# A change to a kernel

A Trainium2 kernel in raw Bass. Each change is traced through the code before it is run; then its result is given, and at the end why.

## The inputs

From the reference program:

~~~python
kernel_name = 'mk_adj_preln_d2_adj_r2_48e021'
~~~

The reference program's inputs, by name, type and shape:

~~~text
x: float32 [16, 512, 384]
adj: bool [16, 512, 512]
L0_gnn_Wq: float32 [384, 384]
L0_gnn_bq: float32 [384]
L0_gnn_Wk: float32 [384, 384]
L0_gnn_bk: float32 [384]
L0_gnn_Wv: float32 [384, 384]
L0_gnn_bv: float32 [384]
L0_gnn_Wf: float32 [384, 384]
L0_gnn_bf: float32 [384]
L1_gnn_W: float32 [12, 384, 32]
L1_gnn_b: float32 [32]
L1_gnn_w_src: float32 [12, 32, 1]
L1_gnn_w_dst: float32 [12, 32, 1]
L1_gnn_H_w: float32 [384, 384]
L1_gnn_H_b: float32 [384]
~~~

## The kernel

This version passes the check below. Parts that the changes do not touch are left out, as marked.

~~~python
from contextlib import ExitStack
import numpy as np
import concourse.bass as bass
from concourse import mybir
F32 = mybir.dt.float32
F32R = mybir.dt.float32r
BF16 = mybir.dt.bfloat16
U8 = mybir.dt.uint8
ALU = mybir.AluOpType
ACT = mybir.ActivationFunctionType
AX_X = mybir.AxisListType.X
START = 1
B, N, D = 16, 512, 384
P = 128
TT = N // P
FC = D // P
NH0, DH0 = 6, 64
NPAIR = NH0 // 2
NH1, DH1 = 12, 32
HG = P // DH1
NG = NH1 // HG
STEPS = NG * TT
EPS = 1e-5
NEG = 9000000000000000.0
SCALE = 1.0 / DH0 ** 0.5
LEAKY = 0.2
# ... lines 27 to 43 stand in the diff
    for _p in range(NPAIR):
        for _i in range(2):
            HOME["turn", _p, _t, _i] = _i
            HOME["s", _p, _t, _i] = 2 + 2 * ((_t + _p // 2) % 2) + _i
AHEAD = {"norm1": 2, "k": 2, "q": 1, "v": 1, "turn": 1, "s": 1}
# ... lines 49 to 52 left out
def both(name, p, t):
    return [(name, p, t, 0), (name, p, t, 1)]
def attention_order():
    order = []
    for p in range(NPAIR):
        for c in range(TT):
            order += both("turn", p, c)
            for tile in S_AFTER.get((p, c), ()):
                order += both("s", *tile)
            order += [("norm1", t) for t in NORM_AFTER.get((p, c), ())]
# ... lines 63 to 65 left out
            order += [("k", KEY_BEHIND[p])]
    return order
# ... lines 68 to 76 stand in the diff
TURN = LAYER2 + attention_order()
def ahead(name):
    return AHEAD.get(name[0], 0)
FIRST = [(0, x) for x in START_UP] + [(ahead(x) - 1, x) for x in attention_order()]
def place(g, *name):
    bank = HOME[name]
    first = [x for x in FIRST if HOME[x[1]] == bank]
    turn = [x for x in TURN if HOME[x] == bank]
    at = g - ahead(name)
# ... lines 86 to 96 left out
def build(nc, x, adj, wq, wk, wv, wf, w1, hw, bc, bf, hb, wsd, ident, pick_in, out):
    with ExitStack() as ctx:
        def sb(name, shape, dt=F32):
            return ctx.enter_context(nc.sbuf_tensor(name, shape, dt))
# ... lines 101 to 106 left out
        ident_f = sb("ident_f", [P, P])
# ... lines 108 to 112 left out
        x_in = sb("x_in", [P, TT, D])
# ... lines 114 to 116 left out
        hn = sb("hn", [P, TT, D])
        mask = sb("mask", [P, TT, N], BF16)
        adjT = sb("adjT", [P, TT, N], BF16)
        hT_hi = [sb("hT1_hi", [P, FC, N], F32R), sb("hT2_hi", [P, FC, N], F32R)]
        hT_lo = [sb("hT1_lo", [P, FC, N], F32R), sb("hT2_lo", [P, FC, N], F32R)]
# ... lines 122 to 132 left out
        v_tok = sb("v_tok", [P, TT, D])
        fin_g = sb("fin_g", [P, D])
        nmax = sb("nmax", [P, NPAIR, TT, 2])
        rsum = sb("rsum", [P, NPAIR, TT, 2])
        rinv = sb("rinv", [P, NPAIR, TT, 2])
        r_rows = sb("r_rows", [P, N], F32R)
        uq_rows = sb("uq_rows", [ROWS, N])
        dstat = sb("dstat", [ROWS, 4])
# ... lines 141 to 147 stand in the diff
            n = int(np.prod(shape))
# ... lines 149 to 155 stand in the diff
        pT_half = [view(4 * k, 2 * TT, 2, DH0) for k in range(2)]
        probs = [view(26 + 8 * i, TT, N) for i in range(4)]
        th = view(0, FC, N)
        numT = view(0, NG, N)
        denT = view(6, N)
        gate = view(8, TT, D)
        h_tok = view(14, TT, D)
        fin_q = view(14, TT, D)
        fin_f = view(20, TT, D)
# ... lines 165 to 170 left out
        feat = view(42, FC, N)
# ... lines 172 to 197 left out
        hi_ready = [sem("hi_ready0"), sem("hi_ready1")]
        xn_ready = sem("xn_ready")
        hn_ready = sem("hn_ready")
# ... lines 201 to 232 left out
        rden_ready = sem("rden_ready")
# ... lines 234 to 244 left out
        def bank_of(g, *name):
            return shared[HOME[name]]
        def mark_full(ins, g, *name):
            ins.then_inc(filled_sem[HOME[name]], 1)
        def mark_drained(ins, g, *name):
            ins.then_inc(drained_sem[HOME[name]], 1)
        def filled(eng, g, *name):
            bank, before = place(g, *name)
            eng.wait_ge(filled_sem[bank], before + 1)
        def drained(eng, g, *name):
            bank, before = place(g, *name)
            eng.wait_ge(drained_sem[bank], START + before + 1)
        def bank_free(eng, g, *name):
            bank, before = place(g, *name)
            eng.wait_ge(drained_sem[bank], START + before)
        def prime(eng, *sems):
            for s in sems:
                eng.sem_inc(s, START)
        def settle(eng):
# ... lines 264 to 269 stand in the diff
            def load_weights(*which):
                for n in which:
                    sp.dma_start(stage[n], w_dram[n].rearrange("(c p) n -> p c n", p=P)).then_inc(weight_in[n], 16)
            def load_x(b):
                sp.dma_start(x_in[:], x[b].rearrange("(t p) d -> p t d", p=P)).then_inc(x_loaded, 16)
# ... lines 275 to 278 left out
            def next_x(b):
                sp.wait_ge(hi_ready[0], (b + 1) * TT)
# ... lines 281 to 320 left out
        def _(pool):
# ... lines 322 to 324 left out
            nc.gpsimd.memset(u_den[:], 0.0).then_inc(pool_setup, 1)
            pool.wait_ge(pool_setup, 3)
            def make_mask(g, t):
# ... lines 328 to 330 left out
                ins = nc.gpsimd.tensor_scalar(mask[:, t], adj_u8[:, t], -NEG, NEG, ALU.mult, ALU.add)
                if t == TT - 1:
                    ins.then_inc(mask_ready, 1)
            def normalise(g, p, t):
                pool.wait_ge(rinv_ready, (g * NPAIR + p) * TT + t + 1)
                settle(pool)
                for i in range(2):
                    pr = probs[p % 2 * 2 + i][:, t]
                    nc.gpsimd.tensor_scalar(pr, pr, rinv[:, p, t, i:i + 1], 1.0,
                                            ALU.mult, ALU.mult).then_inc(probs_ready, 1)
# ... lines 341 to 346 left out
            def norm1(g):
                for t in range(TT):
                    pool.wait_ge(shift_ready[0], g * TT + t + 1)
                    settle(pool)
                    nc.gpsimd.tensor_scalar(x_in[:, t], x_in[:, t], rstd[:, 0, t:t + 1], shift[:, 0, t:t + 1],
                                            ALU.mult, ALU.add).then_inc(xn_ready, 1)
            def make_gate(b, t):
                pool.wait_ge(tanh_ready, b * TT + t + 1)
                settle(pool)
                nc.gpsimd.tensor_scalar(gate[:, t], gate[:, t], 0.5, 0.5, ALU.mult, ALU.add).then_inc(gate_ready, 1)
# ... lines 357 to 363 stand in the diff
            def last_edge(b, n):
                pool.wait_ge(max_ready, b * STEPS + n + 1)
                if n >= 3:
                    pool.wait_ge(agg_done, b * STEPS + n - 2)
                nc.gpsimd.tensor_tensor(edge_at(n, HG - 1), t_ring[:, n % 2], adjT[:, n % TT],
                                        ALU.mult).then_inc(last_edge_ready, 1)
            def add_out(b, t):
# ... lines 371 to 373 left out
                nc.gpsimd.tensor_tensor(fin_g[:], fin_q[:, t], gate[:, t], ALU.mult).then_inc(gated, 1)
# ... lines 375 to 393 left out
            def layer2(b, more, more2):
                root(b, 1)
                pool.wait_ge(hn_ready, (b + 1) * TT)
                for t in range(TT):
                    nc.gpsimd.tensor_tensor(xres[:, t], xres[:, t], hn[:, t], ALU.add).then_inc(resid_ready, 1)
# ... lines 399 to 403 left out
                for t in range(TT):
                    nc.gpsimd.tensor_scalar(hn[:, t], hn[:, t], 1.0, 1.0, ALU.add, ALU.mult).then_inc(h2p_ready, 1)
# ... lines 406 to 440 left out
        def _(act):
            prime(act, num_drained)
            def weight_high(n):
                act.wait_ge(weight_in[n], 16)
                nc.scalar.activation(w_hi[n][:], stage[n], ACT.Copy,
                                     scale=-SCALE if n == "wq" else 1.0).then_inc(split_hi, 1)
            def norm2(b, t):
# ... lines 448 to 459 stand in the diff
                nc.scalar.activation(qk_hi[:, w, p], bank_of(g, name, p)[:], ACT.Identity,
                                     bias=bias_c[:, w * NPAIR + p:w * NPAIR + p + 1]).then_inc(qk_high[name], 1)
            def value(g, t):
                filled(act, g, "v", t)
                mark_drained(nc.scalar.activation(v_tok[:, t], bank_of(g, "v", t)[:, 0:D], ACT.Copy), g, "v", t)
            def exps(g, p, t):
                for i in range(2):
                    n = tile_no(p, t, i)
                    drained(act, g, "s", p, t, i)
# ... lines 469 to 477 left out
            def pT_copy(b, p, c):
                filled(act, b, "turn", p, c, 1)
                mark_drained(nc.scalar.activation(
# ... lines 481 to 486 left out
            def adj_copy(b, c):
                filled(act, b, "adj", c)
                act.wait_ge(edge_ready, START + b * STEPS * (HG - 1))
                act.wait_ge(last_edge_ready, START + b * STEPS)
                mark_drained(nc.scalar.activation(adjT[:, c], bank_of(b, "adj", c)[:, 0:N // 2].bitcast(BF16),
                                                  ACT.Relu, scale=-1.0, bias=1.0), b, "adj", c)
            def elu(b, t):
                act.wait_ge(pos_ready, b * TT + t + 1)
                nc.scalar.activation(fin_f[:, t], fin_f[:, t], ACT.Exp).then_inc(elu_exp, 1)
            def tanh_gate(b, t):
                drained(act, b, "gate", t)
# ... lines 498 to 504 stand in the diff
                nc.scalar.activation(t_ring[:, n % 2], score[HG - 1][:], ACT.Relu, bias=nqT[:, c, h:h + 1]
                                     ).then_inc(relu_ready, 1)
                act.wait_ge(relu_ready, b * STEPS + n + 1)
                nc.scalar.activation(t_ring[:, n % 2], t_ring[:, n % 2], ACT.Identity,
                                     bias=uqT[:, c, DROW + h:DROW + h + 1]).then_inc(max_ready, 1)
            def sums_copy(b, g):
                act.wait_ge(agg_done, b * STEPS + (g + 1) * TT)
                if g == 1:
                    mark_drained(nc.scalar.activation(numT[:, g], bank_of(b, "num", 1)[:], ACT.Copy), b, "num", 1)
                else:
                    nc.scalar.activation(numT[:, g], acc[0][:], ACT.Copy).then_inc(num_drained, 1)
            def attention(g, more, fin):
# ... lines 517 to 520 left out
                exps(g, 1, 3)
                if fin:
# ... lines 523 to 530 stand in the diff
                    elu(g - 1, 1)
                exps(g, 2, 1)
# ... lines 533 to 536 left out
                exps(g, 2, 3)
                if fin:
# ... lines 539 to 546 stand in the diff
                pT_copy(g, 2, 0)
                ctx_high(g, 1)
# ... lines 549 to 558 left out
            def layer2(b, more):
                norm2(b, 0)
                norm2(b, 1)
                adj_copy(b, 0)
                adj_copy(b, 1)
                norm2(b, 2)
# ... lines 565 to 574 stand in the diff
                for c in range(FC):
                    filled(act, b, "feat", c)
                    ps = bank_of(b, "feat", c)
                    nc.scalar.activation(th[:, c], ps[:], ACT.Tanh).then_inc(th_ready, 1)
                    mark_drained(nc.scalar.activation(feat[:, c], ps[:], ACT.Identity,
                                                      bias=bias_c[:, 3 * NPAIR:3 * NPAIR + 1]), b, "feat", c)
                act.wait_ge(logits_b_full, b + 1)
                nc.scalar.activation(rows_b, acc[1][64:64 + ROWS], ACT.Copy).then_inc(logits_b_ready, 1)
# ... lines 583 to 590 stand in the diff
                                     scale=LEAKY - 1.0).then_inc(rows_ready, 1)
                act.wait_ge(logits_used, b + 1)
                nc.scalar.activation(r_full, x_rows, ACT.Exp, scale=1.0 - LEAKY)
                nc.scalar.activation(r_rows[0:NH1], x_rows, ACT.Exp, scale=1.0 - LEAKY).then_inc(rows_ready, 1)
                tanh_gate(b, 0)
# ... lines 596 to 624 stand in the diff
                for name in "kq":
                    qk_hi_copy(0, p, name)
            for t in range(TT):
                value(0, t)
# ... lines 629 to 644 left out
        def _(dve):
            prime(dve, diff_ready, edge_ready, *drained_sem)
            nc.vector.memset(r_rows[:].bitcast(F32), 0.0)
            def weight_low(n):
                i = names.index(n)
                dve.wait_ge(split_hi, i + 1)
                nc.vector.scalar_tensor_tensor(out=w_lo[n][:], in0=stage[n], scalar=-SCALE if n == "wq" else 1.0,
                                               in1=w_hi[n][:].bitcast(F32), op0=ALU.mult,
                                               op1=ALU.subtract).then_inc(split, 1)
            def tile_stats(g, k, t):
                nc.vector.bn_stats(stats[:, k, t], (xres if k else x_in)[:, t]).then_inc(stat_ready[k], 1)
            def mean(g, k, t):
                dve.wait_ge(stat_ready[k], g * TT + t + 1)
                settle(dve)
# ... lines 659 to 663 left out
            def shifts(g, k, t):
                dve.wait_ge(rstd_ready[k], g * TT + t + 1)
# ... lines 666 to 678 stand in the diff
                mark_drained(nc.vector.scalar_tensor_tensor(
                    out=qk_lo[:, w, p], in0=bank_of(g, name, p)[:],
                    scalar=bias_c[:, w * NPAIR + p:w * NPAIR + p + 1], in1=qk_hi[:, w, p].bitcast(F32),
                    op0=ALU.add, op1=ALU.subtract), g, name, p)
            def maxima(g, p, t):
                for i in range(2):
                    n = tile_no(p, t, i)
                    filled(dve, g, "s", p, t, i)
                    if n >= NSM:
                        dve.wait_ge(exp_ready, g * NS + n - NSM + 1)
                    else:
                        dve.wait_ge(exp_ready, g * NS)
                    settle(dve)
                    mark_drained(nc.vector.tensor_tensor_reduce(
                        sm[:, n % NSM], bank_of(g, "s", p, t, i)[:], mask[:, t], 1.0, 3.0e38,
                        ALU.add, ALU.min, nmax[:, p, t, i:i + 1]), g, "s", p, t, i)
            def inverse(g, p, t):
                dve.wait_ge(exp_ready, g * NS + tile_no(p, t, 1) + 1)
                nc.vector.reciprocal(rinv[:, p, t], rsum[:, p, t]).then_inc(rinv_ready, 1)
            def pT_copy(b, p, c):
                filled(dve, b, "turn", p, c, 0)
                mark_drained(nc.vector.tensor_copy(
                    pT_half[c % 2][:, :, 0], bank_of(b, "turn", p, c, 0).rearrange("p (a n) -> p a n", n=DH0)),
                    b, "turn", p, c, 0)
            def ctx_low(b, p):
                dve.wait_ge(ctx_high_ready, b * NPAIR + p + 1)
                nc.vector.scalar_tensor_tensor(out=ctx_lo[:, p], in0=acc[p % 2][:],
                                               scalar=bias_c[:, 2 * NPAIR + p:2 * NPAIR + p + 1],
                                               in1=ctx_hi[:, p].bitcast(F32),
                                               op0=ALU.add, op1=ALU.subtract).then_inc(ctx_ready, 1)
            def residual(b, t):
# ... lines 710 to 712 left out
                mark_drained(nc.vector.tensor_tensor(xres[:, t], bank_of(b, "out", t)[:, 0:D], xb[:, t], ALU.add),
                             b, "out", t)
            def gate_sum(b, t):
# ... lines 716 to 718 left out
                mark_drained(nc.vector.tensor_tensor(gate[:, t], bank_of(b, "gate", t)[:, 0:D], bias_h[:], ALU.add),
                             b, "gate", t)
            def edges(b, n):
                g, c = n // TT, n % TT
                for j in range(HG - 1):
                    if c == 0:
# ... lines 725 to 747 stand in the diff
                dve.wait_ge(elu_exp, b * TT + t + 1)
                nc.vector.scalar_tensor_tensor(out=fin_q[:, t], in0=fin_f[:, t], scalar=1.0,
                                               in1=fin_q[:, t], op0=ALU.min, op1=ALU.add).then_inc(diff_ready, 1)
            def norm1(g):
# ... lines 752 to 755 left out
            def attention(g, more, fin):
# ... lines 757 to 762 left out
                maxima(g, 1, 3)
                if fin:
# ... lines 765 to 768 left out
                inverse(g, 1, 2)
                if fin:
# ... lines 771 to 778 stand in the diff
                    positive(g - 1, 1)
                maxima(g, 2, 1)
                pT_copy(g, 1, 0)
                inverse(g, 2, 0)
                if fin:
                    difference(g - 1, 1)
                maxima(g, 2, 2)
# ... lines 786 to 788 left out
                maxima(g, 2, 3)
                inverse(g, 2, 2)
                if fin:
                    positive(g - 1, 2)
                pT_copy(g, 1, 2)
                inverse(g, 2, 3)
# ... lines 795 to 804 stand in the diff
                if more:
                    qk_low(g + 1, 0, "k")
# ... lines 807 to 817 left out
            def norm2(b, more):
                for t in range(TT):
                    dve.wait_ge(xb_ready, b * TT + t + 1)
                    residual(b, t)
                    drained(dve, b, "out", t)
                    tile_stats(b, 1, t)
                    if t > 0:
                        shifts(b, 1, t - 1)
# ... lines 826 to 835 stand in the diff
            def layer2(b, more, more2):
                if more2:
                    norm1(b + 2)
# ... lines 839 to 841 left out
                settle(dve)
                rows = rows_s
# ... lines 844 to 846 left out
                nc.vector.tensor_reduce(dstat[DROW:ROWS, 0:1], rows[DROW:ROWS], AX_X, ALU.max).then_inc(dstat_step, 1)
                dve.wait_ge(dstat_step, s0 + 2)
                nc.vector.tensor_tensor(dstat[DROW:ROWS, 1:2], dstat[DROW:ROWS, 0:1], dstat[DROW:ROWS, 1:2],
                                        ALU.subtract).then_inc(dstat_step, 1)
                dve.wait_ge(dstat_step, s0 + 3)
                nc.vector.tensor_copy(dstat[0:NH1, 0:2], dstat[DROW:ROWS, 0:2]).then_inc(dstat_step, 1)
                nc.vector.tensor_scalar(dd_rows[DROW:ROWS], rows[DROW:ROWS], dstat[DROW:ROWS, 0:1], None,
                                        ALU.subtract).then_inc(dstat_step, 1)
                dve.wait_ge(dstat_step, s0 + 5)
                nc.vector.tensor_scalar(x_rows, rows[0:NH1], dstat[0:NH1, 0:1], dstat[0:NH1, 1:2],
# ... lines 857 to 859 left out
                filled(dve, b, "uq", 0)
# ... lines 861 to 867 stand in the diff
                                        ALU.subtract).then_inc(rlo_ready, 1)
                gate_sum(b, 2)
                drained(dve, b, "uq", 0)
# ... lines 871 to 876 left out
                if more:
                    dve.wait_ge(mask_ready, b + 2)
# ... lines 879 to 892 stand in the diff
                for t in range(TT):
                    step(0, 0, t)
            dve.wait_ge(consts_in, 16 * NCONST)
            nc.vector.tensor_copy(ident_b[:], ident_f[:])
            nc.vector.tensor_copy(pick[:], pick_stage)
            nc.vector.tensor_scalar(bias_c[:, 0:NPAIR], bias_c[:, 0:NPAIR], -SCALE, None,
                                    ALU.mult).then_inc(consts_ready, 1)
            dve.wait_ge(consts_ready, 1)
# ... lines 901 to 907 stand in the diff
                    qk_low(0, p, name)
            norm1(1)
            dve.wait_ge(mask_ready, 1)
            for t in range(TT):
                maxima(0, 0, t)
                if t > 0:
                    inverse(0, 0, t - 1)
# ... lines 915 to 937 left out
        def _(pe):
            pe.wait_ge(consts_in, 16 * NCONST)
            def three(ps, l_hi, l_lo, r_hi, r_lo):
                for c in range(FC):
                    for i, (l, r) in enumerate(((l_hi, r_hi), (l_hi, r_lo), (l_lo, r_hi))):
                        ins = nc.tensor.matmul(ps, l(c), r(c), start=(c == 0 and i == 0),
                                               stop=(c == FC - 1 and i == 2))
                return ins
            def cols(t, lo):
# ... lines 947 to 960 stand in the diff
                                whole(hT_hi[k]), whole(hT_lo[k])), g, name, c)
            def by_node(g, name, l_hi, l_lo, w, t):
                bank_free(pe, g, name, t)
                mark_full(three(bank_of(g, name, t)[:, 0:D], cols(l_hi, t * P), cols(l_lo, t * P), whole(w_hi[w]),
                                whole(w_lo[w])), g, name, t)
            def hT_ready(g, k):
                for t in range(TT):
                    drained(pe, g, ("norm1", "norm2")[k], t)
            def query_key(g, p, name):
                by_feature(g, name, "w" + name, 0, p)
            def values(g, t):
                by_node(g, "v", hT_hi[0], hT_lo[0], "wv", t)
            def scores(g, p, t):
                if t == 0:
                    drained(pe, g, "q", p)
                    drained(pe, g, "k", p)
                if p == 0 and t < 2 and not (isinstance(g, int) and g == 0):
                    if t == 0:
                        pe.wait_ge(edge_ready, START + g * STEPS * (HG - 1) - 1)
                    else:
                        pe.wait_ge(edge_ready, START + g * STEPS * (HG - 1))
                        pe.wait_ge(relu_ready, g * STEPS)
                for i in range(2):
                    bank_free(pe, g, "s", p, t, i)
                q = slice(t * P, (t + 1) * P)
                terms = ((qk_hi, qk_hi), (qk_lo, qk_hi), (qk_hi, qk_lo))
                for n, (l, r) in enumerate(terms):
                    for i in range(2):
                        rows = slice(i * DH0, (i + 1) * DH0)
                        ins = nc.tensor.matmul(bank_of(g, "s", p, t, i)[:], l[rows, 0, p, q], r[rows, 1, p],
                                               start=(n == 0), stop=(n == len(terms) - 1))
                        if n == len(terms) - 1:
                            mark_full(ins, g, "s", p, t, i)
            def turn_probs(b, p, c):
# ... lines 995 to 999 left out
                for i in range(2):
                    for t in range(TT):
                        for half in range(2):
                            rows = slice(half * DH0, (half + 1) * DH0)
                            at = (i * TT + t) * DH0
                            ins = nc.tensor.transpose(bank_of(b, "turn", p, c, half)[:, at:at + DH0],
# ... lines 1006 to 1009 left out
            def context(b, p, c):
# ... lines 1011 to 1014 left out
                for i in range(2):
                    drained(pe, b, "turn", p, c, i)
                for i in range(2):
                    f = (2 * p + i) * DH0
                    ins = nc.tensor.matmul(acc[p % 2][i * DH0:(i + 1) * DH0], v_tok[:, c, f:f + DH0],
                                           pT[c % 2][:, i], start=(c == 0), stop=(c == TT - 1))
                if c == TT - 1:
                    ins.then_inc(ctx_full, 1)
            def turn_adj(b, c):
                bank_free(pe, b, "adj", c)
                for t in range(TT):
                    ins = nc.tensor.transpose(bank_of(b, "adj", c)[:, t * P // 2:(t + 1) * P // 2].bitcast(BF16),
                                              mask[:, t, c * P:(c + 1) * P], ident_b[:])
                mark_full(ins, b, "adj", c)
            def gate_product(b, t):
                by_node(b, "gate", hT_hi[1], hT_lo[1], "hw", t)
            def logits(b, c):
                pe.wait_ge(th_ready, b * FC + c + 1)
                if c == 0:
                    pe.wait_ge(ctx_ready, b * NPAIR + 2)
                lo = 64 * (c % 2)
                ins = nc.tensor.matmul(acc[1][lo:lo + ROWS], wsd_f[:, c], th[:, c], start=(c < 2), stop=(c > 0),
# ... lines 1037 to 1048 stand in the diff
                        pe.wait_ge(edge_ready, START + b * STEPS * (HG - 1) + (g * TT - 1) * (HG - 1) + j + 1)
                    else:
# ... lines 1051 to 1057 stand in the diff
                g, c = n // TT, n % TT
                pe.wait_ge(edge_ready, START + b * STEPS * (HG - 1) + (n + 1) * (HG - 1))
# ... lines 1060 to 1064 left out
                num = bank_of(b, "num", 1) if g == 1 else acc[0]
                if c == 0 and g == 1:
                    bank_free(pe, b, "num", 1)
# ... lines 1068 to 1074 stand in the diff
                if g == 1 and c == TT - 1:
                    mark_full(ins, b, "num", 1)
                for j in range(HG):
                    ins = nc.tensor.matmul(acc[1][j * DH1:j * DH1 + NG], u_den[:, c, g, j],
# ... lines 1079 to 1094 stand in the diff
                        turn_probs(g, p, c)
                        for tile in S_AFTER.get((p, c), ()):
# ... lines 1097 to 1103 stand in the diff
                            context(g, p, c - 1)
                    context(g, p, TT - 1)
# ... lines 1106 to 1109 left out
            def layer2(b, more):
                pe.wait_ge(ctx_ready, (b + 1) * NPAIR)
                for t in range(TT):
# ... lines 1113 to 1124 stand in the diff
                for c in range(FC):
                    by_feature(b, "feat", "w1", 1, c)
                for c in range(FC):
# ... lines 1128 to 1135 stand in the diff
                bank_free(pe, b, "uq", 0)
                settle(pe)
                for c in range(TT):
                    ins = nc.tensor.transpose(bank_of(b, "uq", 0)[:, c * ROWS:(c + 1) * ROWS],
                                              uq_rows[:, c * P:(c + 1) * P], ident_f[0:ROWS, 0:ROWS])
                mark_full(ins, b, "uq", 0)
                gate_product(b, 2)
                pe.wait_ge(rlo_ready, b + 1)
# ... lines 1144 to 1149 stand in the diff
                    aggregate(b, n)
# ... lines 1151 to 1178 stand in the diff
                for name in "kq":
                    query_key(0, p, name)
            pe.wait_ge(split, 3)
            for t in range(TT):
                values(0, t)
            for t in range(TT):
                scores(0, 0, t)
# ... lines 1186 to 1231 left out
~~~

## The check

Each version is built for the chip and then run in the instruction-level simulator with its race detector on. The run must end, and the outputs must be finite and agree with the reference within bounds. A version can fail by a data race, a semaphore race, a deadlock, NaN or inf, wrong values, a read of memory that it has not written, or a refusal by the build. The simulator fills memory that was never written with NaN and refuses most reads of bytes that still belong to an earlier tile.

## Change 1, to the kernel above

~~~diff
--- before.py
+++ after.py
@@ -27,17 +27,20 @@
 DROW = 32
 ROWS = DROW + NH1
 NSM = 4
+TANH_AT = {2: 1, 3: 2, 6: 3}
 SPREADS = (3, 0, 1, 2)
+def head_of(g, j):
+    return j // 2 * 2 * NG + 2 * g + j % 2
 HOME = {
     ("k", 0): 2, ("k", 1): 3, ("k", 2): 5, ("q", 0): 1, ("q", 1): 4, ("q", 2): 1,
-    ("v", 0): 1, ("v", 1): 1, ("v", 2): 1, ("v", 3): 0,
+    ("v", 0): 0, ("v", 1): 1, ("v", 2): 0, ("v", 3): 1,
     ("out", 0): 3, ("out", 1): 4, ("out", 2): 5, ("out", 3): 0,
     ("adj", 0): 1, ("adj", 1): 2, ("adj", 2): 3, ("adj", 3): 4,
     ("norm2", 0): 5, ("norm2", 1): 0, ("norm2", 2): 2, ("norm2", 3): 3,
     ("feat", 0): 5, ("feat", 1): 0, ("feat", 2): 2,
     ("gate", 0): 0, ("gate", 1): 1, ("gate", 2): 0, ("gate", 3): 1,
     ("tok", 0): 3, ("tok", 1): 4, ("tok", 2): 5, ("tok", 3): 2, ("uq", 0): 5,
-    ("num", 1): 0, ("fin", 0): 0, ("fin", 1): 0, ("fin", 2): 1, ("fin", 3): 1,
+    ("num", 1): 0, ("fin", 0): 0, ("fin", 1): 1, ("fin", 2): 0, ("fin", 3): 1,
     ("norm1", 0): 2, ("norm1", 1): 3, ("norm1", 2): 4, ("norm1", 3): 5,
 }
 for _t in range(TT):
@@ -68,9 +71,9 @@
 LAYER2 = ([("out", t) for t in range(TT)] + [("adj", c) for c in range(TT)]
           + [("norm2", 0), ("norm2", 1), ("q", 0), ("norm2", 2), ("norm2", 3), ("q", 1),
              ("feat", 0), ("feat", 1), ("feat", 2), ("tok", 0), ("tok", 1), ("tok", 2), ("tok", 3),
-             ("gate", 0), ("gate", 1), ("uq", 0), ("gate", 2), ("gate", 3), ("q", 2), ("num", 1), ("v", 0)]
-          + both("s", 0, 0) + both("s", 0, 1) + [("v", 1), ("fin", 0)] + both("s", 0, 2) + [("v", 2), ("fin", 1)]
-          + both("s", 0, 3) + [("fin", 2), ("v", 3), ("fin", 3)] + both("s", 1, 0))
+             ("gate", 0), ("gate", 1), ("uq", 0), ("gate", 2), ("gate", 3), ("v", 0), ("q", 2), ("num", 1), ("v", 1)]
+          + both("s", 0, 0) + both("s", 0, 1) + [("fin", 0), ("fin", 1)] + both("s", 0, 2) + [("v", 2)]
+          + both("s", 0, 3) + [("v", 3), ("fin", 2), ("fin", 3)] + both("s", 1, 0))
 START_UP = ([("norm1", t) for t in range(TT)]
             + [("k", 0), ("q", 0), ("k", 1), ("q", 1), ("k", 2), ("q", 2), ("v", 0), ("v", 1), ("v", 2), ("v", 3)]
             + [x for t in range(TT) for x in both("s", 0, t)] + both("s", 1, 0))
@@ -141,7 +144,7 @@
         uqT = sb("uqT", [P, TT, ROWS])
         nqT = sb("nqT", [P, TT, NH1])
         u_den = sb("u_den", [P, TT, NG, HG, NG])
-        rden = sb("rden", [P, TT, NG, HG])
+        rden = sb("rden", [P, TT, NH1])
         KB = 256
         arena = sb("arena", [P, 58 * KB])
         def view(start_kb, *shape):
@@ -149,7 +152,7 @@
             v = arena[:, int(start_kb * KB):int(start_kb * KB) + n]
             if len(shape) == 1:
                 return v
-            names_ = "abc"[:len(shape)]
+            names_ = "abcd"[:len(shape)]
             return v.rearrange("p (%s) -> p %s" % (" ".join(names_), " ".join(names_)),
                                **{c: s for c, s in zip(names_, shape)})
         pT = [view(4 * k, 2, N) for k in range(2)]
@@ -264,6 +267,12 @@
             eng.sem_inc(waits_passed[eng.engine], 1)
         def tile_no(p, t, i):
             return (p * TT + t) * 2 + i
+        def halves(tensor, m):
+            pair, half = m // 2, m % 2
+            return tensor[:, :, pair * 2 * P:(pair + 1) * 2 * P].rearrange(
+                "p c (t h n) -> p t c h n", t=2, h=2)[:, :, :, half]
+        def turned(bank_, blocks):
+            return bank_[:, 0:2 * blocks * DH0].rearrange("p (t c n) -> p t c n", t=2, c=blocks)
         block = ctx.enter_context(nc.Block())
         @block.sync
         def _(sp):
@@ -357,7 +366,8 @@
             def times_u(b, c):
                 if c == 0:
                     drained(pool, b, "uq", 0)
-                drained(pool, b, "tok", c)
+                drained(pool, b, "tok", c // 2 * 2)
+                drained(pool, b, "tok", c // 2 * 2 + 1)
                 h = h_tok[:, c].rearrange("p (a e) -> p a e", a=NH1)
                 nc.gpsimd.tensor_tensor(h, h, uqT[:, c, 0:NH1].unsqueeze(2).to_broadcast([P, NH1, DH1]),
                                         ALU.mult).then_inc(hu_ready, 1)
@@ -448,12 +458,15 @@
                 act.wait_ge(shift_ready[1], b * TT + t + 1)
                 nc.scalar.activation(hn[:, t], xres[:, t], ACT.Relu,
                                      bias=shift[:, 1, t:t + 1], scale=rstd[:, 1, t:t + 1]).then_inc(hn_ready, 1)
-            def turned_high(g, k, t):
-                name = ("norm1", "norm2")[k]
-                filled(act, g, name, t)
-                nc.scalar.activation(hT_hi[k][:, :, t * P:(t + 1) * P],
-                                     bank_of(g, name, t)[:, 0:D].rearrange("p (c n) -> p c n", c=FC),
-                                     ACT.Relu).then_inc(hi_ready[k], 1)
+            def turned_high1(g, t):
+                filled(act, g, "norm1", t)
+                nc.scalar.activation(hT_hi[0][:, :, t * P:(t + 1) * P],
+                                     bank_of(g, "norm1", t)[:, 0:D].rearrange("p (c n) -> p c n", c=FC),
+                                     ACT.Relu).then_inc(hi_ready[0], 1)
+            def turned_high2(b, m):
+                filled(act, b, "norm2", m)
+                nc.scalar.activation(halves(hT_hi[1], m), turned(bank_of(b, "norm2", m), FC),
+                                     ACT.Copy).then_inc(hi_ready[1], 1)
             def qk_hi_copy(g, p, name):
                 w = "qk".index(name)
                 filled(act, g, name, p)
@@ -498,7 +511,7 @@
                 nc.scalar.activation(gate[:, t], gate[:, t], ACT.Tanh, scale=0.5).then_inc(tanh_ready, 1)
             def last_maxima(b, n):
                 g, c = n // TT, n % TT
-                h = g * HG + HG - 1
+                h = head_of(g, HG - 1)
                 if c == 0:
                     act.wait_ge(r_spread, b * NH1 + g * HG + SPREADS.index(HG - 1) + 1)
                 act.wait_ge(last_edge_ready, START + b * STEPS + max(n - 1, 0))
@@ -523,8 +536,8 @@
                     elu(g - 1, 0)
                 pT_copy(g, 0, 2)
                 if more:
-                    turned_high(g + 1, 0, 0)
-                    turned_high(g + 1, 0, 1)
+                    turned_high1(g + 1, 0)
+                    turned_high1(g + 1, 1)
                 pT_copy(g, 0, 3)
                 exps(g, 2, 0)
                 if fin:
@@ -539,8 +552,8 @@
                     elu(g - 1, 2)
                 pT_copy(g, 1, 2)
                 if more:
-                    turned_high(g + 1, 0, 2)
-                    turned_high(g + 1, 0, 3)
+                    turned_high1(g + 1, 2)
+                    turned_high1(g + 1, 3)
                 pT_copy(g, 1, 3)
                 if fin:
                     elu(g - 1, 3)
@@ -565,10 +578,10 @@
                 adj_copy(b, 2)
                 norm2(b, 3)
                 adj_copy(b, 3)
-                turned_high(b, 1, 0)
-                turned_high(b, 1, 1)
-                turned_high(b, 1, 2)
-                turned_high(b, 1, 3)
+                turned_high2(b, 0)
+                turned_high2(b, 1)
+                turned_high2(b, 2)
+                turned_high2(b, 3)
                 if more:
                     qk_hi_copy(b + 1, 0, "q")
                     qk_hi_copy(b + 1, 1, "q")
@@ -583,8 +596,9 @@
                 act.wait_ge(gated, START + b * TT)
                 for t in range(TT):
                     filled(act, b, "tok", t)
-                    mark_drained(nc.scalar.activation(h_tok[:, t], bank_of(b, "tok", t)[:, 0:D], ACT.Copy),
-                                 b, "tok", t)
+                    mark_drained(nc.scalar.activation(
+                        h_tok[:, t // 2 * 2:t // 2 * 2 + 2].rearrange("p t (c h n) -> p t c h n", c=FC, h=2)[:, :, :, t % 2],
+                        turned(bank_of(b, "tok", t), FC), ACT.Copy), b, "tok", t)
                 act.wait_ge(dstat_step, b * 5 + 5)
                 nc.scalar.activation(uq_rows[0:NH1], dd_rows[DROW:ROWS], ACT.Exp)
                 nc.scalar.activation(uq_rows[DROW:ROWS], dd_rows[DROW:ROWS], ACT.Exp,
@@ -596,29 +610,30 @@
                 drained(act, b, "uq", 0)
                 for n in range(STEPS):
                     last_maxima(b, n)
-                    if n < 3:
-                        tanh_gate(b, n + 1)
+                    if more and n == 1:
+                        value(b + 1, 0)
+                    if n in TANH_AT:
+                        tanh_gate(b, TANH_AT[n])
                     if more and n == 4:
                         qk_hi_copy(b + 1, 2, "q")
                     if n % TT == 1 and n > 1:
                         sums_copy(b, n // TT - 1)
                     if more and n == 8:
-                        value(b + 1, 0)
+                        value(b + 1, 1)
                 if more:
                     exps(b + 1, 0, 0)
                 sums_copy(b, NG - 1)
                 if more:
-                    value(b + 1, 1)
                     exps(b + 1, 0, 1)
                     value(b + 1, 2)
                     exps(b + 1, 0, 2)
+                    value(b + 1, 3)
                     exps(b + 1, 0, 3)
-                    value(b + 1, 3)
                     exps(b + 1, 1, 0)
             weight_high("wk")
             weight_high("wq")
             for t in range(TT):
-                turned_high(0, 0, t)
+                turned_high1(0, t)
             weight_high("wv")
             act.wait_ge(consts_ready, 1)
             for p in range(NPAIR):
@@ -666,13 +681,17 @@
                 nc.vector.scalar_tensor_tensor(out=shift[:, k, t:t + 1], in0=mv[:, k, t, 0:1], scalar=-1.0,
                                                in1=rstd[:, k, t:t + 1], op0=ALU.mult, op1=ALU.mult
                                                ).then_inc(shift_ready[k], 1)
-            def turned_low(g, k, t):
-                name = ("norm1", "norm2")[k]
-                dve.wait_ge(hi_ready[k], g * TT + t + 1)
-                s = slice(t * P, (t + 1) * P)
+            def turned_low1(g, t):
+                dve.wait_ge(hi_ready[0], g * TT + t + 1)
+                tile = slice(t * P, (t + 1) * P)
                 mark_drained(nc.vector.scalar_tensor_tensor(
-                    out=hT_lo[k][:, :, s], in0=bank_of(g, name, t)[:, 0:D].rearrange("p (c n) -> p c n", c=FC),
-                    scalar=0.0, in1=hT_hi[k][:, :, s].bitcast(F32), op0=ALU.max, op1=ALU.subtract), g, name, t)
+                    out=hT_lo[0][:, :, tile], in0=bank_of(g, "norm1", t)[:, 0:D].rearrange("p (c n) -> p c n", c=FC),
+                    scalar=0.0, in1=hT_hi[0][:, :, tile].bitcast(F32), op0=ALU.max, op1=ALU.subtract), g, "norm1", t)
+            def turned_low2(b, m):
+                dve.wait_ge(hi_ready[1], b * TT + m + 1)
+                mark_drained(nc.vector.tensor_tensor(
+                    halves(hT_lo[1], m), turned(bank_of(b, "norm2", m), FC), halves(hT_hi[1], m).bitcast(F32),
+                    ALU.subtract), b, "norm2", m)
             def qk_low(g, p, name):
                 w = "qk".index(name)
                 dve.wait_ge(qk_high[name], g * NPAIR + p + 1)
@@ -725,23 +744,25 @@
                         dve.wait_ge(r_spread, b * NH1 + g * HG + SPREADS.index(j) + 1)
                     if j == 0 and n >= 3:
                         dve.wait_ge(agg_done, b * STEPS + n - 2)
-                    q = DROW + g * HG + j
+                    q = DROW + head_of(g, j)
                     nc.vector.scalar_tensor_tensor(out=edge_at(n, j), in0=score[j][:],
                                                    scalar=uqT[:, c, q:q + 1], in1=adjT[:, c],
                                                    op0=ALU.max, op1=ALU.mult).then_inc(edge_ready, 1)
-            def inverse_den(b, t):
-                filled(dve, b, "fin", t)
-                nc.vector.reciprocal(rden[:, t], bank_of(b, "fin", t)[:, D:N].rearrange("p (j s) -> p s j", j=HG)
-                                     [:, 0:NG]).then_inc(rden_ready, 1)
-            def divide(b, t):
-                dve.wait_ge(rden_ready, b * TT + t + 1)
+            def inverse_den(b, m):
+                tiles, heads = slice(m // 2 * 2, m // 2 * 2 + 2), slice(m % 2 * 2 * NG, (m % 2 + 1) * 2 * NG)
+                sums = turned(bank_of(b, "fin", m), NG + 1)[:, :, NG].rearrange("p t (j s) -> p t s j", j=2)
+                nc.vector.reciprocal(rden[:, tiles, heads].rearrange("p t (g j) -> p t g j", g=NG),
+                                     sums[:, :, 0:NG]).then_inc(rden_ready, 1)
+            def divide(b, m):
+                dve.wait_ge(rden_ready, b * TT + m + 1)
+                tiles, heads = slice(m // 2 * 2, m // 2 * 2 + 2), slice(m % 2 * 2 * NG, (m % 2 + 1) * 2 * NG)
                 mark_drained(nc.vector.tensor_tensor(
-                    fin_f[:, t].rearrange("p (a e) -> p a e", a=NH1),
-                    bank_of(b, "fin", t)[:, 0:D].rearrange("p (a e) -> p a e", a=NH1),
-                    rden[:, t].rearrange("p g j -> p (g j)").unsqueeze(2).to_broadcast([P, NH1, DH1]),
-                    ALU.mult), b, "fin", t)
+                    fin_f[:, tiles].rearrange("p t (a e) -> p t a e", e=DH1)[:, :, heads],
+                    bank_of(b, "fin", m).rearrange("p (t a e) -> p t a e", t=2, e=DH1)[:, :, 0:2 * NG],
+                    rden[:, tiles, heads].unsqueeze(3).to_broadcast([P, 2, 2 * NG, DH1]), ALU.mult), b, "fin", m)
             def positive(b, t):
-                drained(dve, b, "fin", t)
+                drained(dve, b, "fin", t // 2 * 2)
+                drained(dve, b, "fin", t // 2 * 2 + 1)
                 nc.vector.scalar_tensor_tensor(out=fin_q[:, t], in0=fin_f[:, t], scalar=0.0, in1=hn[:, t],
                                                op0=ALU.max, op1=ALU.subtract).then_inc(pos_ready, 1)
             def difference(b, t):
@@ -771,8 +792,8 @@
                     difference(g - 1, 0)
                 inverse(g, 1, 3)
                 if more:
-                    turned_low(g + 1, 0, 0)
-                    turned_low(g + 1, 0, 1)
+                    turned_low1(g + 1, 0)
+                    turned_low1(g + 1, 1)
                 pT_copy(g, 0, 3)
                 maxima(g, 2, 0)
                 if fin:
@@ -795,10 +816,10 @@
                 if fin:
                     difference(g - 1, 2)
                 if more:
-                    turned_low(g + 1, 0, 2)
+                    turned_low1(g + 1, 2)
                 pT_copy(g, 1, 3)
                 if more:
-                    turned_low(g + 1, 0, 3)
+                    turned_low1(g + 1, 3)
                 if fin:
                     positive(g - 1, 3)
                 pT_copy(g, 2, 0)
@@ -826,10 +847,10 @@
                     mean(b, 1, t)
                     variance(b, 1, t)
                 shifts(b, 1, TT - 1)
-                turned_low(b, 1, 0)
-                turned_low(b, 1, 1)
-                turned_low(b, 1, 2)
-                turned_low(b, 1, 3)
+                turned_low2(b, 0)
+                turned_low2(b, 1)
+                turned_low2(b, 2)
+                turned_low2(b, 3)
                 if more:
                     qk_low(b + 1, 0, "q")
                     qk_low(b + 1, 1, "q")
@@ -861,7 +882,9 @@
                 uq_ps = bank_of(b, "uq", 0)[:, 0:TT * ROWS].rearrange("p (c r) -> p c r", c=TT)
                 nc.vector.tensor_scalar(nqT[:], uq_ps[:, :, DROW:ROWS], -1.0, None, ALU.mult)
                 for g in range(NG):
-                    nc.vector.tensor_copy(u_den[:, :, g, :, g], uq_ps[:, :, g * HG:(g + 1) * HG])
+                    nc.vector.tensor_copy(
+                        u_den[:, :, g, :, g].rearrange("p c (h j) -> p c h j", h=2),
+                        uq_ps[:, :, 0:NH1].rearrange("p c (h g j) -> p c h g j", h=2, g=NG)[:, :, :, g])
                 mark_drained(nc.vector.tensor_copy(uqT[:], uq_ps), b, "uq", 0)
                 dve.wait_ge(rows_ready, 2 * b + 2)
                 nc.vector.tensor_tensor(r_rows[DROW:ROWS], r_full, r_rows[0:NH1].bitcast(F32),
@@ -879,14 +902,22 @@
                     maxima(b + 1, 0, 0)
                 dve.wait_ge(agg_done, (b + 1) * STEPS)
                 nc.vector.tensor_copy(denT, acc[1][:]).then_inc(den_drained, 1)
-                for t in range(TT):
-                    if more and t < TT - 1:
-                        maxima(b + 1, 0, t + 1)
-                    if more:
-                        inverse(b + 1, 0, t)
-                    inverse_den(b, t)
-                    divide(b, t)
-                if more:
+                if more:
+                    maxima(b + 1, 0, 1)
+                    inverse(b + 1, 0, 0)
+                for m in range(2):
+                    inverse_den(b, m)
+                    divide(b, m)
+                if more:
+                    maxima(b + 1, 0, 2)
+                    inverse(b + 1, 0, 1)
+                    maxima(b + 1, 0, 3)
+                    inverse(b + 1, 0, 2)
+                for m in range(2, 4):
+                    inverse_den(b, m)
+                    divide(b, m)
+                if more:
+                    inverse(b + 1, 0, 3)
                     maxima(b + 1, 1, 0)
             dve.wait_ge(x_loaded, 16)
             for step in (tile_stats, mean, variance, shifts):
@@ -901,7 +932,7 @@
             weight_low("wk")
             weight_low("wq")
             for t in range(TT):
-                turned_low(0, 0, t)
+                turned_low1(0, t)
             weight_low("wv")
             for p in range(NPAIR):
                 for name in "kq":
@@ -947,14 +978,30 @@
                 return lambda c: t[:, c, lo:lo + P]
             def whole(t):
                 return lambda c: t[:, c, :]
-            def turn_norm(g, k, t):
-                name = ("norm1", "norm2")[k]
-                bank_free(pe, g, name, t)
-                pe.wait_ge((xn_ready, hn_ready)[k], g * TT + t + 1)
+            def turn_halves(banks, blocks, source):
+                for t in range(2):
+                    for c in range(blocks):
+                        for half in range(2):
+                            rows = slice(half * DH0, (half + 1) * DH0)
+                            at = (t * blocks + c) * DH0
+                            ins = nc.tensor.transpose(banks[half][0][:, at:at + DH0], source(t, c)[rows],
+                                                      ident_f[rows, rows])
+                            if (t, c) == (1, blocks - 1):
+                                mark_full(ins, *banks[half][1])
+            def turn_norm1(g, t):
+                bank_free(pe, g, "norm1", t)
+                pe.wait_ge(xn_ready, g * TT + t + 1)
                 for c in range(FC):
-                    ins = nc.tensor.transpose(bank_of(g, name, t)[:, c * P:(c + 1) * P],
-                                              (x_in, hn)[k][:, t, c * P:(c + 1) * P], ident_f[:])
-                mark_full(ins, g, name, t)
+                    ins = nc.tensor.transpose(bank_of(g, "norm1", t)[:, c * P:(c + 1) * P],
+                                              x_in[:, t, c * P:(c + 1) * P], ident_f[:])
+                mark_full(ins, g, "norm1", t)
+            def turn_norm2(b, pair):
+                for half in range(2):
+                    bank_free(pe, b, "norm2", 2 * pair + half)
+                pe.wait_ge(hn_ready, b * TT + 2 * pair + 2)
+                settle(pe)
+                turn_halves([(bank_of(b, "norm2", 2 * pair + half), (b, "norm2", 2 * pair + half)) for half in range(2)],
+                            FC, lambda t, c: hn[:, 2 * pair + t, c * P:(c + 1) * P])
             def by_feature(g, name, w, k, c):
                 bank_free(pe, g, name, c)
                 mark_full(three(bank_of(g, name, c)[:], cols(w_hi[w], c * P), cols(w_lo[w], c * P),
@@ -1037,12 +1084,12 @@
                                        skip_group_check=True)
                 if c > 0:
                     ins.then_inc((logits_b_full, logits_full)[c - 1], 1)
-            def turn_feat(b, t):
-                bank_free(pe, b, "tok", t)
-                for c in range(FC):
-                    ins = nc.tensor.transpose(bank_of(b, "tok", t)[:, c * P:(c + 1) * P],
-                                              feat[:, c, t * P:(t + 1) * P], ident_f[:])
-                mark_full(ins, b, "tok", t)
+            def turn_feat(b, pair):
+                for half in range(2):
+                    bank_free(pe, b, "tok", 2 * pair + half)
+                settle(pe)
+                turn_halves([(bank_of(b, "tok", 2 * pair + half), (b, "tok", 2 * pair + half)) for half in range(2)], FC,
+                            lambda t, c: feat[:, c, (2 * pair + t) * P:(2 * pair + t + 1) * P])
             def spread(b, g, j):
                 if g > 0:
                     if j < HG - 1:
@@ -1051,7 +1098,7 @@
                         pe.wait_ge(relu_ready, b * STEPS + g * TT)
                 else:
                     drained(pe, b, *(("tok", 3), ("tok", 0), ("tok", 1), ("uq", 0))[j])
-                h = g * HG + j
+                h = head_of(g, j)
                 nc.tensor.matmul(score[j][:], pick[:, h:h + 1].to_broadcast([P, P]), r_rows[:], start=True,
                                  stop=True).then_inc(r_spread, 1)
             def aggregate(b, n):
@@ -1068,7 +1115,7 @@
                 if c == 0 and g == 2:
                     pe.wait_ge(num_drained, START + b * 2 + 1)
                 for j in range(HG):
-                    f = (g * HG + j) * DH1
+                    f = head_of(g, j) * DH1
                     ins = nc.tensor.matmul(num[j * DH1:(j + 1) * DH1], h_tok[:, c, f:f + DH1],
                                            edge_at(n, j), start=(c == 0), stop=(c == TT - 1),
                                            skip_group_check=True)
@@ -1079,16 +1126,16 @@
                                            edge_at(n, j), start=(n == 0),
                                            stop=(n == STEPS - 1), skip_group_check=True)
                 ins.then_inc(agg_done, 1)
-            def turn_sums(b, t):
-                if t == 0:
+            def turn_sums(b, pair):
+                if pair == 0:
                     pe.wait_ge(num_drained, START + (b + 1) * 2)
                     drained(pe, b, "num", 1)
                     pe.wait_ge(den_drained, b + 1)
-                bank_free(pe, b, "fin", t)
-                ps = bank_of(b, "fin", t)
-                for g in range(NG):
-                    nc.tensor.transpose(ps[:, g * P:(g + 1) * P], numT[:, g, t * P:(t + 1) * P], ident_f[:])
-                mark_full(nc.tensor.transpose(ps[:, D:N], denT[:, t * P:(t + 1) * P], ident_f[:]), b, "fin", t)
+                for half in range(2):
+                    bank_free(pe, b, "fin", 2 * pair + half)
+                settle(pe)
+                turn_halves([(bank_of(b, "fin", 2 * pair + half), (b, "fin", 2 * pair + half)) for half in range(2)], NG + 1,
+                            lambda t, c: (numT[:, c] if c < NG else denT)[:, (2 * pair + t) * P:(2 * pair + t + 1) * P])
             def attention(g, more):
                 for p in range(NPAIR):
                     for c in range(TT):
@@ -1097,7 +1144,7 @@
                             scores(g, *tile)
                         if more:
                             for t in NORM_AFTER.get((p, c), ()):
-                                turn_norm(g + 1, 0, t)
+                                turn_norm1(g + 1, t)
                             if (p, c) in KEY_AFTER:
                                 query_key(g + 1, KEY_AFTER[p, c], "k")
                         if c > 0:
@@ -1113,12 +1160,10 @@
                     by_node(b, "out", ctx_hi, ctx_lo, "wf", t)
                 for c in range(TT):
                     turn_adj(b, c)
-                turn_norm(b, 1, 0)
-                turn_norm(b, 1, 1)
+                turn_norm2(b, 0)
                 if more:
                     query_key(b + 1, 0, "q")
-                turn_norm(b, 1, 2)
-                turn_norm(b, 1, 3)
+                turn_norm2(b, 1)
                 if more:
                     query_key(b + 1, 1, "q")
                 hT_ready(b, 1)
@@ -1128,8 +1173,8 @@
                     logits(b, c)
                 for c in range(FC):
                     drained(pe, b, "feat", c)
-                for t in range(TT):
-                    turn_feat(b, t)
+                for pair in range(2):
+                    turn_feat(b, pair)
                 gate_product(b, 0)
                 gate_product(b, 1)
                 pe.wait_ge(rows_ready, 2 * b + 1)
@@ -1144,6 +1189,8 @@
                 for j in SPREADS:
                     spread(b, 0, j)
                 gate_product(b, 3)
+                if more:
+                    values(b + 1, 0)
                 for n in range(STEPS):
                     if more and n == STEPS - 1:
                         scores(b + 1, 0, 0)
@@ -1151,28 +1198,23 @@
                     if more and n == 1:
                         query_key(b + 1, 2, "q")
                     if more and n == 5:
-                        values(b + 1, 0)
+                        values(b + 1, 1)
                     if n in (1, 5):
                         for j in SPREADS:
                             spread(b, n // TT + 1, j)
                 if more:
                     scores(b + 1, 0, 1)
-                    values(b + 1, 1)
                 turn_sums(b, 0)
                 if more:
                     scores(b + 1, 0, 2)
                     values(b + 1, 2)
+                    scores(b + 1, 0, 3)
+                    values(b + 1, 3)
                 turn_sums(b, 1)
-                if more:
-                    scores(b + 1, 0, 3)
-                turn_sums(b, 2)
-                if more:
-                    values(b + 1, 3)
-                turn_sums(b, 3)
                 if more:
                     scores(b + 1, 1, 0)
             for t in range(TT):
-                turn_norm(0, 0, t)
+                turn_norm1(0, t)
             hT_ready(0, 0)
             pe.wait_ge(split, 2)
             for p in range(NPAIR):
~~~

### Trace

1. The hunks, in order.
   - Constants: `TANH_AT`, `head_of`. `HOME` moves v (banks 0,1,0,1) and fin (0,1,0,1).
   - `LAYER2`: v0 goes before q2, and fin comes in pairs.
   - `rden` becomes [P, TT, NH1]; `view` takes four names.
   - New helpers `halves` and `turned`.
   - `times_u` waits for two tok banks.
   - ACT: `turned_high1/2`, head index in `last_maxima`, tok copy by halves, tanh and value schedule.
   - DVE: `turned_low1/2`, head index in `edges`, new `inverse_den`/`divide`/`positive`, `u_den` copy, tail schedule.
   - PE: `turn_halves`, `turn_norm1/2`, `turn_feat`, head index in `spread`/`aggregate`, `turn_sums` by pair, tail schedule.

2. Is `head_of` a permutation? `j // 2 * 2 * NG + 2 * g + j % 2` gives 0,1,6,7 for g=0, 2,3,8,9 for g=1 and 4,5,10,11 for g=2. All 12 heads occur once. `edges`, `last_maxima`, `spread` and `aggregate` all use it. The `u_den` copy reads `(h g j)` with h=2, g=3, j=2, so index 6h+2g+j, into slot 2h+j. That equals `head_of(g, 2h+j)`, so the values match.

3. Does norm2 land in the right columns? In `turn_halves`, half 0 transposes token rows 0..63 of `hn[:, 2*pair+t, c*P:...]` into column `(t*3+c)*64`. The last block starts at 320, so 384 columns are used. `turned(bank, 3)` reads t, c, n over 384 columns. `halves` writes column pair*256 + t*128 + half*64 + n of chunk c. For m=3 that is 256 + t*128 + 64 + n, correct. Each operand has three free dims. `turned_low2` has one PSUM input and one SBUF input, which the Trainium skill's PSUM page allows for VectorE. The relu is already in `hn`, so `ACT.Copy` and a plain subtract are consistent.

4. Are the fills of the two halves marked properly? The halves go to different banks. The final transpose at (t, c) = (1, blocks-1) of each half carries `mark_full`. The TensorE page says matmuls complete in program order, so that increment covers the earlier blocks of its bank. Within one `turn_halves` call the two row tiles never share a bank: norm2 uses 5/0 and 2/3, tok uses 3/4 and 5/2, fin uses 0/1. This closes a bank conflict between the two row tiles of one call.

5. Does tok keep feature order? Half 1 reads partitions 64..127 of `feat[:, c]` and lands at `(t*3+c)*64`. ACT writes `h_tok` through `(c h n)` with h=`t % 2`, giving feature c*128+64+n. Each `h_tok` tile now needs both banks. `times_u` at c=0 waits for tok 0 and tok 1, and at c=2 for tok 2 and tok 3. Closed.

6. Can the new bank order deadlock? In bank 0 the order is gate 2, v 0, num 1, fin 0, then fin 2 and v 2 in the order given by the list. PE issues gate 2, gate 3, values 0, then num at n=4. ACT drains v0 after `last_maxima` n=1, before num needs the bank. In bank 1 the order is gate 3, q 2, v 1, fin 1, v 3, fin 3. PE issues q2 at n=1, v1 at n=5, then `turn_sums(b, 0)`, v3 and `turn_sums(b, 1)`. For bank 0 the tail is fin 0, v 2, fin 2, the same in list and code. ACT drains v1 at n=8 and v2 between `exps`. No cycle shows.

7. Is the fin layout right? With blocks=4, half 0 puts heads 2g, 2g+1 at (t*4+g)*64, and the denominators at t*256+192 with j*32+s inside. `turned(..., NG + 1)[:, :, NG]` takes those 64 columns and `(j s) -> s j` keeps s<3. They go to `rden` heads 6*half+2g+j, matching `head_of`. `divide` reads 6 of the 8 blocks of 32 per t, which are 192 numerator columns. Shapes are [P, 2, 6, 32] on every operand. Values are right once the bank is filled.

8. Who orders the fin bank's fill before its first DVE read? The old function began with `filled(dve, b, "fin", t)`. The new `inverse_den(b, m)` has only the slices, `sums = turned(bank_of(b, "fin", m), NG + 1)...` and `nc.vector.reciprocal(...)`. No wait remains in it. `divide` waits `rden_ready` at b*TT+m+1, which is DVE's own increment.

9. Does another DVE wait cover it? For b=0 the tail is: `agg_done` >= 12, the `denT` copy incrementing `den_drained`, `maxima(b + 1, 0, 1)`, `inverse(b + 1, 0, 0)`, `inverse_den(b, 0)`. `maxima` waits for the s fills of (0,1). PE issues `scores(b + 1, 0, 1)` before `turn_sums(b, 0)`, so those fills say nothing about fin. `inverse` waits for `exp_ready` of tile (0,0), earlier still. PE's `turn_sums(b, 0)` itself waits `den_drained` >= b+1 plus the num drains, so its transposes only start after the DVE copy. Nothing carries their completion back to DVE before the reciprocal.

10. Do m=1, m=2 and m=3 fare better? m=1 reads bank 1 right after m=0 with only `rden_ready` between. Before m=2, `maxima(b + 1, 0, 3)` waits on the scores issued before `turn_sums(b, 1)`, so fin 2 and fin 3 are equally open. In the last batch, with `more` false, the reciprocal follows the `denT` copy directly. `divide` then reads the same banks in the same unordered way.

11. Could an earlier failure mask this? The start-up path changes only names, and the layer 2 parts before the tail check out above. Banks 0 and 1 had earlier num and v/q/gate data written, so the premature read meets written bytes rather than never-written ones. The fault is a VectorE read of fin bank 0 against TensorE transposes into the same bank. The PSUM page treats such an overlap as a bank collision, and no semaphore separates the two.

12. Weighing: the head permutation, the half layouts and the bank rotation hold. The lost `filled` wait leaves every fin read unordered on every batch, first at b=0, m=0. Wrong or stale denominators would be a consequence, but the race detector should meet the unordered PSUM access first. The forecast is a data race.

Verdict before the run: it fails with a data race (chance of passing: 3 in 100).

### Result

The version failed with a data race.

~~~text
PsumBankConflict: PSUM bank conflict (core 0): PE WRITE(work0) and the earlier DVE READ(work0) both use PSUM bank 0, partitions 0-31, and nothing orders them: the earlier instruction is DVE instruction #241 and engine PE is only synchronized with DVE instructions through #235.
Prior Instruction I-2355 : DVE Reciprocal out=[dt.float32@rden_set:[[48, 128], [12, 2], [1, 6]]] in=[dt.float32@work0_set+192:[[512, 128], [256, 2], [1, 3], [32, 2]]]  update:S[rden_ready]++1
Current Instruction I-4392 :  PE Matmult out=[dt.float32@work0_set:[[512, 128], [1, 64]]] in=[dt.float32@ident_f_set:[[128, 64], [1, 64]], dt.float32@arena_set:[[14848, 64], [1, 128]]] start_tensor_calc=True stop_tensor_calc=True is_transpose=True tile_size=(64, 128) tile_position=(0, 0) 
  Fi
~~~

## Trying a fix

Step 8 found it: DVE instruction #241, the reciprocal into `rden`, reads bank 0 without a wait, and the message's PE transpose I-4392 into `work0` is the unordered fill. The message is cut. Each `inverse_den` has to wait for its own fin bank, which also covers `divide`.

~~~diff
--- before.py
+++ after.py
@@ -750,4 +750,5 @@
                                                    op0=ALU.max, op1=ALU.mult).then_inc(edge_ready, 1)
             def inverse_den(b, m):
+                filled(dve, b, "fin", m)
                 tiles, heads = slice(m // 2 * 2, m // 2 * 2 + 2), slice(m % 2 * 2 * NG, (m % 2 + 1) * 2 * NG)
                 sums = turned(bank_of(b, "fin", m), NG + 1)[:, :, NG].rearrange("p t (j s) -> p t s j", j=2)
~~~

The restored wait puts every reciprocal after the last transpose of its own bank, for all four values of m, and `divide` follows on the same engine. The chief risk is a deadlock in the tail: DVE now holds `maxima(b + 1, 0, 2)` until fin 0 and fin 1 are filled, but PE issues them after `scores(b + 1, 0, 1)`, whose needs DVE has already met. A second hidden fault in the half layouts stays possible, yet a pass is likely. Chance of passing: 85 in 100.

The patched version passed the check.

The pass confirms that the lost fill wait was the fault and that the deadlock feared in the forecast does not occur; the patched version was not run on a chip. The patch cures the fault for all four `m` and adds no more order than the reads need. It gives up nothing of the change, and the printed code shows no other place to mend. The half layouts passed only together with the rest.

## Why change 1 failed

The PSUM page of the Trainium skill decides the case: two engines may not use one bank and quadrant at the same time, so a semaphore has to separate them. Before the change, `filled(dve, b, "fin", t)` did that. On a chip the faulty version would let the reciprocal read the bank's earlier data, and an overlap would give a collision error and wrong data (not run).

The trace in hindsight. The forecast of a data race was right. Step 8 decided it by noticing the lost `filled`, and steps 9 and 10 tested the main other waits that could cover the read. One remark in step 11 is false: the start-up path does not change only in names, because `values(0, t)` also takes the new v banks from `HOME`. That does not touch the verdict. The message confirms bank 0 and m=0; it does not print the batch, so b=0 is likely only. The pass of the patched version supports, in the simulator, what steps 2 to 7 conclude on the head order, the half layouts and the bank rotation.

To carry over. When a consumer of a PSUM bank is rewritten for a new layout, list the waits at the head of the old function and find for each, in the new code, the same wait or another that gives the same order. A later wait on the same engine's own semaphore, or on a tile the producer issued earlier, does not replace the fill wait.
